# A change to a kernel

A Trainium2 kernel in Tile for eight cores. Each change is traced through the code before it is run; then its result is given, and at the end why.

## The inputs

From the reference program:

~~~python
kernel_name = 'mk_macaron_d1_jaxref_r8_2dfe1f'
_drawn_inputs = setup_float32
def setup_float32(seed: int=0):
    np.random.seed(seed)
    _w = jnp.asarray
    def _L0_attn_setup():
        import jax, jax.numpy as jnp
        import numpy as np
        HEADS = 16
        DIM_HEAD = 64
        SEG = 64
        THETA = 10000.0
        NEG_INF = -1e+30
        def _rotate_half(t):
            t2 = t.reshape(*t.shape[:-1], t.shape[-1] // 2, 2)
            return jnp.stack((-t2[..., 1], t2[..., 0]), axis=-1).reshape(t.shape)
        key = jax.random.key(0)
        ks = jax.random.split(key, 4)
        b, n, d = (2, 512, 128)
        dim_inner = HEADS * DIM_HEAD
        seq = jax.random.normal(ks[0], (b, n, d), dtype=jnp.float32)
        g_norm = jnp.ones((d,), dtype=jnp.float32)
        W_qkv = jax.random.normal(ks[1], (d, 3 * dim_inner), dtype=jnp.float32) * d ** (-0.5)
        W_out = jax.random.normal(ks[2], (dim_inner, d), dtype=jnp.float32) * dim_inner ** (-0.5)
        pm = jax.random.normal(ks[3], (2, HEADS, 16, DIM_HEAD), dtype=jnp.float32) * 0.02
        return {'seq': seq, 'g_norm': g_norm, 'W_qkv': W_qkv, 'W_out': W_out, 'pm': pm}
    _L0_attn_in = _L0_attn_setup()
    def _L0_ffn_setup():
        import jax, jax.numpy as jnp
        import numpy as np
        D_MODEL = 128
        N_EXPERTS = 8
        TOP_K = 2
        HIDDEN = 4 * D_MODEL
        key = jax.random.key(0)
        ks = jax.random.split(key, 6)
        B, S = (2, 256)
        x = jax.random.normal(ks[0], (B, S, D_MODEL), dtype=jnp.float32)
        shared_w1 = jax.random.normal(ks[1], (HIDDEN, D_MODEL), dtype=jnp.float32) * 0.02
        shared_w2 = jax.random.normal(ks[2], (D_MODEL, HIDDEN), dtype=jnp.float32) * 0.02
        experts_w1 = jax.random.normal(ks[3], (N_EXPERTS, HIDDEN, D_MODEL), dtype=jnp.float32) * 0.02
        experts_w2 = jax.random.normal(ks[4], (N_EXPERTS, D_MODEL, HIDDEN), dtype=jnp.float32) * 0.02
        gate_w = jax.random.normal(ks[5], (N_EXPERTS, D_MODEL), dtype=jnp.float32) * 0.02
        return {'x': x, 'shared_w1': shared_w1, 'shared_w2': shared_w2, 'experts_w1': experts_w1, 'experts_w2': experts_w2, 'gate_w': gate_w}
    _L0_ffn_in = _L0_ffn_setup()
    _d = {'L0_attn_seq': _L0_attn_in['seq'], 'L0_attn_g_norm': _L0_attn_in['g_norm'], 'L0_attn_W_qkv': _L0_attn_in['W_qkv'], 'L0_attn_W_out': _L0_attn_in['W_out'], 'L0_attn_pm': _L0_attn_in['pm'], 'L0_ffn_shared_w1': _L0_ffn_in['shared_w1'], 'L0_ffn_shared_w2': _L0_ffn_in['shared_w2'], 'L0_ffn_experts_w1': _L0_ffn_in['experts_w1'], 'L0_ffn_experts_w2': _L0_ffn_in['experts_w2'], 'L0_ffn_gate_w': _L0_ffn_in['gate_w']}
    _x0 = _d['L0_attn_seq']
    _d['L0_attn_seq'] = jax.random.normal(jax.random.fold_in(jax.random.key(0), 1), (8, 256, 128), dtype=_x0.dtype)
    del _x0
    return _d
def setup_float32(seed=0):
    import zlib
    import numpy as np
    out = dict(_drawn_inputs(seed))
    spreads = {'L0_attn_g_norm': (1.0, 0.2)}
    factors = {'L0_attn_pm': 31.897}
    for name, (base, spread) in spreads.items():
        noise = np.random.default_rng([zlib.crc32(name.encode()), seed]).standard_normal(out[name].shape)
        drawn = base * np.exp(spread * noise) if base else spread * noise
        out[name] = jnp.asarray(drawn.astype(out[name].dtype))
    for name, factor in factors.items():
        out[name] = (out[name] * factor).astype(out[name].dtype)
    return out
def setup_inputs():
    return {k: jnp.asarray(v).astype(jnp.bfloat16) for k, v in setup_float32(0).items()}
~~~

## The kernel

This version passes the check below.

~~~python
import numpy as np
import ml_dtypes
import concourse.bass as bass
import concourse.tile as tile
from concourse import mybir
BF = mybir.dt.bfloat16
F32 = mybir.dt.float32
AF = mybir.ActivationFunctionType
OP = mybir.AluOpType
AX = mybir.AxisListType
NEG = -1.0e30
BIG = 3.0e38
EPS_LN = 1e-5
EPS_RMS = float(np.finfo(np.float32).eps)
NWARM = 17
EPS_ATT = EPS_RMS * EPS_LN / (1.0 + EPS_RMS)
ALL = [list(range(8))]
def input_shard_spec():
    return {"L0_attn_seq": (("core_a", "core_b", "hbm"), None, None)}
def _consts():
    p = np.arange(128)
    c = p % 32
    t = np.arange(256)
    inv = 1.0 / (np.float32(10000.0) ** (np.arange(0, 64, 2, dtype=np.float32) / np.float32(64)))
    ang = t[None, :].astype(np.float32) * inv[c][:, None]
    cos, sin = np.cos(ang), np.sin(ang)
    i64 = np.arange(64)
    mask = np.where(i64[None, :] <= (p % 64)[:, None], 0.0, NEG)
    maskT = np.zeros((128, 64))
    maskT[64:] = np.where(i64[:, None] <= i64[None, :], 0.0, NEG)
    idd = np.concatenate([np.eye(64)] * 2)
    lsel = np.zeros((128, 4, 2, 64))
    psel = np.zeros((128, 2, 4, 16))
    dlt = np.zeros((128, 4))
    for seg in range(2):
        for h4 in range(4):
            for g in range(4):
                r = 32 * seg + h4 * 4 + g
                lsel[r, h4, seg] = -1.0
                psel[r, seg, h4] = -1.0
                dlt[r, g] = 1.0
    lsel[64:] = np.eye(64)[:, None, None, :]
    rt = np.zeros((128, 4, 64))
    rt[64:] = maskT[64:, None, :]
    hm = np.zeros((128, 8))
    sm = np.zeros((128, 2))
    for r in range(128):
        hm[r, r // 32] = 1.0
        hm[r, 4 + (r // 16) % 4] = 1.0
        sm[r, r // 64] = 1.0
    parts = [("ident", np.eye(128)), ("hm", hm), ("idd", idd), ("dlt", dlt), ("sm", sm), ("mask", mask), ("cos", cos), ("sin", sin),
             ("lsel", lsel.reshape(128, -1)), ("psel", psel.reshape(128, -1)), ("rt", rt.reshape(128, -1)), ("rt1", rt.reshape(128, -1))]
    off, o = {}, 0
    for n, a in parts:
        off[n] = (o, o + a.shape[1])
        o += a.shape[1]
    arr = np.concatenate([a for _, a in parts], axis=1).astype(ml_dtypes.bfloat16)
    return arr, off
def kernel(tc, ins, outs):
    nc = tc.nc
    with tc.tile_pool(name="w", bufs=1) as wp, tc.tile_pool(name="sb", bufs=1) as sb, \
            tc.tile_pool(name="wk", bufs=2) as wk:
        _body(nc, tc, ins, outs, wp, sb, wk)
def _body(nc, tc, ins, outs, wp, sb, wk):
    pp = tc.psum_pool(name="ps", bufs=1)
    ppool = pp.__enter__()
    ps = dict(n=0, h=[], y=[])
    def banks(h=None, y=None, hl="", yl=""):
        ps["h"], ps["y"] = h or ps["h"], y or ps["y"]
        ps["hl"], ps["yl"] = [int(c) for c in hl], [int(c) for c in yl]
    def bank(kind):
        if ps[kind + "l"]:
            return ps[kind + "l"].pop(0)
        ps[kind].append(ps[kind].pop(0))
        return ps[kind][-1]
    banks(hl="020020420420", yl="456" "6745" "67676767453")
    def ptile(shape, dt, b):
        ps["n"] += 1
        return ppool.tile(shape, dt, name=f"ps{ps['n']}", offset=2048 * b)
    def hps():
        return ptile([128, 2, 512], F32, bank("h"))
    def yps(shape=(128, 512), dt=F32):
        return ptile(list(shape), dt, bank("y"))
    arr, off = _consts()
    NA = off["hm"][1]
    cd = nc.inline_tensor(arr, name="kconst")
    xin = ins["L0_attn_seq"][0].rearrange("(c p) d -> p c d", p=128)
    xbf = sb.tile([128, 2, 128], BF, name="xbf")
    nc.sync.dma_start(out=xbf[:], in_=xin)
    warm = wp.tile([128, 256], BF, name="warm")
    nc.vector.memset(warm[:], 0.0)
    tiny = wp.tile([1, 8], F32, name="tiny")
    nc.scalar.activation(tiny[:, 0:1], warm[0:1, 0:1], AF.Silu)
    cst = wp.tile([128, arr.shape[1]], BF, name="cst")
    nc.scalar.dma_start(out=cst[:, 0:NA], in_=cd[:, 0:NA])
    def C(n, rows=slice(0, 128)):
        a, b = off[n]
        return cst[rows, a:b]
    ident = C("ident")
    gw = wp.tile([8, 128], BF, name="gw")
    nc.scalar.dma_start(out=gw[:], in_=ins["L0_ffn_gate_w"][:, :])
    gn = wp.tile([128, 1], BF, name="gn")
    nc.scalar.dma_start(out=gn[:], in_=ins["L0_attn_g_norm"].rearrange("(d o) -> d o", o=1))
    pmk = wp.tile([16, 1024], BF, name="pmk")
    nc.scalar.dma_start(out=pmk[:].rearrange("p (h d) -> p h d", d=64), in_=ins["L0_attn_pm"][0].rearrange("h p d -> p h d"))
    s1n = wp.tile([128, 4, 128], BF, name="s1n")
    nc.scalar.dma_start(out=s1n[:], in_=ins["L0_ffn_shared_w1"].rearrange("(p c) d -> p c d", c=4))
    s2n = wp.tile([128, 512], BF, name="s2n")
    nc.scalar.dma_start(out=s2n[:], in_=ins["L0_ffn_shared_w2"][:, :])
    w1T, w2T = [], []
    w1d = ins["L0_ffn_experts_w1"].rearrange("e h d -> (e h) d")
    w2d = ins["L0_ffn_experts_w2"].rearrange("e d h -> (e d) h")
    pmv = wp.tile([128, 4, 64], BF, name="pmv")
    def pm_loads():
        for s in range(2):
            nc.gpsimd.dma_start(out=pmv[64 * s:64 * s + 64], in_=ins["L0_attn_pm"][1].rearrange("(g h) p d -> (h p) g d", h=4))
    w1t, w2t = [], []
    for lo in range(0, 8, 2):
        w1t.append(wp.tile([128, 1, 1024], BF, name=f"w1_{lo}"))
        w2t.append(wp.tile([128, 4, 256], BF, name=f"w2_{lo}"))
        for r in range(2):
            w1T.append(lambda c, a=w1t[-1], r=r: a[:, 0, r * 512 + c * 128: r * 512 + c * 128 + 128])
            w2T.append(lambda c, b=w2t[-1], r=r: b[:, c, r * 128:(r + 1) * 128])
    for w, k in ((1, 0), (2, 0), (1, 1), (2, 1), (1, 2), (1, 3), (2, 2), (2, 3)):
        if w == 1:
            nc.sync.dma_start_transpose(out=w1t[k][:], in_=w1d[k * 1024:k * 1024 + 1024, :])
        else:
            nc.sync.dma_start_transpose(out=w2t[k][:], in_=w2d[k * 256:k * 256 + 256, :])
    sw1 = wp.tile([128, 4, 128], BF, name="sw1")
    sw2 = wp.tile([128, 4, 128], BF, name="sw2")
    w1T.append(lambda c: sw1[:, c, :])
    w2T.append(lambda c: sw2[:, c, :])
    wq = wp.tile([128, 3072], BF, name="wq")
    nc.sync.dma_start(out=wq[:, 0:2048], in_=ins["L0_attn_W_qkv"][:, 0:2048])
    nc.sync.dma_start(out=cst[:, NA:], in_=cd[:, NA:])
    nc.sync.dma_start(out=wq[:, 2048:3072], in_=ins["L0_attn_W_qkv"][:, 2048:3072])
    wo = wp.tile([128, 8, 128], BF, name="wo")
    nc.sync.dma_start(out=wo[:], in_=ins["L0_attn_W_out"].rearrange("(c p) d -> p c d", p=128))
    mhalf = wp.tile([128, 2], F32, name="mhalf")
    nc.gpsimd.memset(mhalf[:], -0.5)
    mv = wp.tile([128, 2, 8], F32, name="mv")
    nc.gpsimd.memset(mv[:], -BIG)
    lx = wp.tile([128, 2, 16], F32, name="lx")
    nc.gpsimd.memset(lx[:], -BIG)
    lsel, psel = C("lsel").rearrange("p (h j) -> p h j", j=128), C("psel")
    RT = [C(n).rearrange("p (g i) -> p g i", i=64) for n in ("rt", "rt1")]
    m2, vaug = [], []
    for T in range(2):
        c = wp.tile([128, 32], BF, name=f"m2_{T}")
        nc.gpsimd.memset(c[:], 0.0)
        m2.append(c)
        c = wp.tile([128, 16, 65], BF, name=f"vaug{T}")
        nc.gpsimd.memset(c[:, :, 64:65], 1.0)
        vaug.append(c)
    gwT = wp.tile([128, 8], BF, name="gwT")
    def ln_stats(xts, eps):
        n = len(xts)
        mvv = wk.tile([128, 2, 2], F32, name="bnag", tag="bnag")
        sts = []
        for xt in xts:
            st = wk.tile([128, 6], F32, name="bnst", tag="bnst")
            nc.vector.bn_stats(st[:], xt)
            sts.append(st)
        for i in range(n):
            nc.vector.bn_aggr(mvv[:, i], sts[i][:])
        rs = wk.tile([128, 2], F32, name="rs", tag="rs")
        nc.vector.tensor_scalar(mvv[:, 0:n, 1], mvv[:, 0:n, 1], scalar1=eps, scalar2=None, op0=OP.add)
        nc.gpsimd.tensor_tensor(rs[:, 0:n], mvv[:, 0:n, 1], mhalf[:, 0:n], OP.pow)
        return [(mvv[:, i], rs[:, i:i + 1]) for i in range(n)]
    def ln_xn(xt, mr):
        xn = wk.tile([128, 128], BF, name="xn", tag="xn")
        nc.vector.tensor_scalar(xn[:], xt, scalar1=mr[0][:, 0:1], scalar2=mr[1], op0=OP.subtract, op1=OP.mult)
        return xn
    def ln_tr(xn, big=False):
        if big:
            tp = hps()[:, 0, 0:64].bitcast(BF)
        else:
            tp = yps((128, 128), BF)[:]
        nc.tensor.transpose(tp, xn[:], ident)
        return tp
    def ln_evac(dst, tp, scale=None):
        if scale is None:
            nc.vector.tensor_copy(dst, tp)
        else:
            nc.vector.tensor_scalar(dst, tp, scalar1=scale, scalar2=None, op0=OP.mult)
    def gate_pe(xnTs):
        lp = yps()
        for i, x in enumerate(xnTs):
            nc.tensor.matmul(lp[:, i * 8:i * 8 + 8], x, gwT[:], start=True, stop=True, skip_group_check=True)
        return lp
    def gating(lp, Ts):
        n, t0 = len(Ts), Ts[0]
        L = lx[:, t0:t0 + n]
        nc.vector.tensor_copy(L[:, :, 0:8], lp[:, 0:8 * n].rearrange("p (n e) -> p n e", e=8))
        yield
        m8 = wk.tile([128, 2, 8], F32, name="m8", tag="m8")
        for i in range(n):
            nc.vector.max(m8[:, i], L[:, i, 0:8])
        d = wk.tile([128, 2], F32, name="gd", tag="gd")
        nc.gpsimd.tensor_tensor(d[:, 0:n], m8[:, 0:n, 0], m8[:, 0:n, 1], OP.subtract)
        w = wk.tile([128, 2, 8], F32, name="gw2", tag="gw2")
        for i in range(n):
            nc.gpsimd.tensor_scalar(w[:, i], L[:, i, 0:8], scalar1=m8[:, i, 0:1], scalar2=2.0, op0=OP.is_ge, op1=OP.mult)
        nc.gpsimd.tensor_scalar(w[:, 0:n], w[:, 0:n], scalar1=-1.0, scalar2=None, op0=OP.add)
        yield
        nc.vector.tensor_copy(mv[:, t0:t0 + n, 0:2], m8[:, 0:n, 0:2])
        yield
        L2 = wk.tile([128, 2, 16], F32, name="L2", tag="L2")
        for i in range(n):
            nc.vector.match_replace(out=L2[:, i], in_to_replace=mv[:, t0 + i], in_values=L[:, i], imm_value=BIG)
        q = wk.tile([128, 2, 8], F32, name="gq", tag="gq")
        nc.gpsimd.tensor_scalar(q[:, 0:n], L2[:, 0:n, 0:8], scalar1=1.0e38, scalar2=0.25, op0=OP.is_ge, op1=OP.mult)
        nc.gpsimd.tensor_tensor(w[:, 0:n], w[:, 0:n], q[:, 0:n], OP.mult)
        yield
        th = wk.tile([128, 2], F32, name="gp", tag="gp")
        nc.scalar.activation(th[:, 0:n], d[:, 0:n], AF.Tanh, scale=0.5)
        yield
        gt = wk.tile([128, 2, 8], F32, name="gt", tag="gt", bufs=3)
        for i in range(n):
            nc.vector.scalar_tensor_tensor(gt[:, i], w[:, i], th[:, i:i + 1], q[:, i], op0=OP.mult, op1=OP.add)
            gts[Ts[i]] = gt[:, i]
        yield
    def steps(g, n):
        for _ in range(n):
            next(g)
    GROUPS = [(0, 1), (2, 3), (8,), (4, 5), (6, 7)]
    def ffn_h(xnT, es, parts=1):
        n = 4 * len(es)
        hs = wk.tile([128, 8, 128], BF, name="hs", tag="hs", bufs=7)
        if parts == 1:
            hvs = [hps()[:].rearrange("p a (b t) -> p (a b) t", t=128)]
        else:
            b = bank("h")
            hvs = [ptile([128, 4, 128], F32, b + k)[:] for k in range(2)]
        m = n // parts
        for k, hv in enumerate(hvs):
            for i in range(m):
                j = k * m + i
                nc.tensor.matmul(hv[:, i, :], w1T[es[j // 4]](j % 4), xnT, start=True, stop=True)
            nc.scalar.activation(hs[:, k * m:k * m + m], hv[:, 0:m], AF.Silu)
        return hs
    def ffn_y(hs, es, gtf, src, acc, last=None, defer=None, accb=None):
        yp = yps()
        for k, e in enumerate(es):
            for c in range(4):
                nc.tensor.matmul(yp[:, k * 128:(k + 1) * 128], hs[:, k * 4 + c, :], w2T[e](c), start=(k == 0 and c == 0),
                                 stop=True, skip_group_check=True)
        def add(k, e):
            gt = gtf() if callable(gtf) else gtf
            y = yp[:, k * 128:(k + 1) * 128]
            if accb is not None and e % 2:
                if e == 1:
                    nc.vector.tensor_scalar(accb, y, scalar1=gt[:, e:e + 1], scalar2=None, op0=OP.mult)
                else:
                    nc.vector.scalar_tensor_tensor(accb, y, gt[:, e:e + 1], accb, op0=OP.mult, op1=OP.add)
                return
            if accb is not None and e == 8:
                nc.vector.scalar_tensor_tensor(acc, y, 0.5, acc, op0=OP.mult, op1=OP.add)
                nc.vector.tensor_tensor(last, acc, accb, OP.add)
                return
            o = last if (last is not None and e == es[-1]) else acc
            nc.vector.scalar_tensor_tensor(o, y, 0.5 if e == 8 else gt[:, e:e + 1], src if e == 0 else acc, op0=OP.mult, op1=OP.add)
        for k, e in enumerate(es):
            if defer is None:
                add(k, e)
            else:
                defer.append(lambda k=k, e=e: add(k, e))
    hmf = wp.tile([128, 8], F32, name="hmf")
    gnf = wp.tile([128, 1], F32, name="gnf")
    pk = wp.tile([128, 4, 2, 16], BF, name="pk")
    pkb = wp.tile([128, 8, 4, 16], BF, name="pkb")
    pmvb = wp.tile([128, 4, 4, 65], BF, name="pmvb")
    QK = [wp.tile([128, 4, 4, 2, 80], BF, name=f"QK{T}") for T in range(2)]
    pkv = pk[:].rearrange("p g e k -> p (g e) k")
    def consts0():
        pps = yps()
        for g in range(4):
            for e in range(2):
                nc.tensor.matmul(pps[:, (g * 2 + e) * 16:(g * 2 + e) * 16 + 16], pmk[:, g * 256 + e: (g + 1) * 256: 2],
                                 C("ident", slice(0, 16))[:, 0:16], start=True, stop=True)
        nc.vector.tensor_copy(pk[:].rearrange("p a b c -> p (a b c)"), pps[:, 0:128])
        nc.vector.tensor_copy(hmf[:], C("hm"))
    def consts1():
        pm_loads()
        for T in range(2):
            for s in range(2):
                nc.gpsimd.tensor_copy(QK[T][:, :, 2:4, s, 64:80], pk[:])
        for k in range(4):
            nc.gpsimd.tensor_copy(pmvb[:, k, :, 64], hmf[:, 4:8])
    def consts2():
        nc.vector.tensor_scalar(gnf[:], gn[:], scalar1=float((1.0 + EPS_RMS) ** -0.5), scalar2=None, op0=OP.mult)
        for h in range(4):
            nc.vector.tensor_scalar(pkb[:, :, h, :], pkv, scalar1=hmf[:, h:h + 1], scalar2=None, op0=OP.mult)
    def consts3(x, eng):
        eng.tensor_scalar(pmvb[:, :, x, 0:64], pmv[:], scalar1=hmf[:, 4 + x:5 + x], scalar2=None, op0=OP.mult)
    every = [sb.tile([128, 8, 128], BF, name=f"every{T}") for T in range(2)]
    o = outs[0].rearrange("r (c a b) d -> c r a (b d)", c=2, a=16)
    x3, x3b = ([sb.tile([128, 128], F32, name=f"x3{n}_{T}") for T in range(2)] for n in "ab")
    xfT = [sb.tile([128, 128], BF, name=f"xfT_{T}") for T in range(2)]
    yo = [sb.tile([128, 128], BF, name=f"yo{T}") for T in range(2)]
    xaT = [sb.tile([128, 128], BF, name=f"xaT{T}") for T in range(2)]
    x2 = [sb.tile([128, 128], F32, name=f"x2_{T}") for T in range(2)]
    st8 = [dict() for _ in range(2)]
    def qk_pe(T, u, split=False):
        if split:
            hvs = [yps()[:].rearrange("p (b t) -> p b t", t=128) for _ in range(2)]
        else:
            hp = hps()
            hvs = [hp[:, k].rearrange("p (b t) -> p b t", t=128) for k in range(2)]
        qs = wk.tile([128, 8, 128], BF, name="qs", tag="qs", bufs=3)
        st8[T]["qs", u] = qs
        for w in range(2):
            ra = wk.tile([128, 8, 128], BF, name=f"r{w}", tag=f"r{w}")
            st8[T]["r", u, w] = ra
        for k in range(2):
            g = 2 * u + k
            for j, (base, e) in enumerate(((0, 0), (0, 1), (1024, 0), (1024, 1))):
                nc.tensor.matmul(hvs[k][:, j, :], wq[:, base + g * 256 + e: base + (g + 1) * 256: 2], xaT[T][:], start=True, stop=True)
            if split:
                nc.scalar.copy(qs[:, 4 * k:4 * k + 4], hvs[k])
        if not split:
            nc.scalar.copy(qs[:], hp[:].rearrange("p a (b t) -> p (a b) t", t=128))
    def rope_mul(T, u, w, eng=None, part=(0, 8)):
        a, b = part
        cs = C(("cos", "sin")[w])[:, T * 128:(T + 1) * 128].unsqueeze(1).to_broadcast([128, b - a, 128])
        (eng or nc.vector).tensor_tensor(st8[T]["r", u, w][:, a:b], st8[T]["qs", u][:, a:b], cs, OP.mult)
    def rope_add(T, u, w, eng):
        dst = QK[T][:, 2 * u:2 * u + 2].rearrange("p g j s k -> p (g j) s k")[:, :, :, 0:64]
        a, b = (st8[T]["r", u, i][:].rearrange("p j (s k) -> p j s k", k=64) for i in range(2))
        eng.tensor_tensor(dst[:, w::2], a[:, w::2], b[:, 1 - w::2], OP.add if w else OP.subtract)
    def v_pe(T):
        for n in range(2):
            yp = yps()
            nc.tensor.matmul(yp[:], xaT[T][:], wq[:, 2048 + n * 512: 2048 + (n + 1) * 512], start=True, stop=True)
            nc.scalar.copy(vaug[T][:, 8 * n:8 * n + 8, 0:64], yp[:].rearrange("p (b d) -> p b d", d=64))
    def hd(pair, h4):
        return pair[h4 // 2][:, h4 % 2]
    def s_mask(T):
        pr = [hps(), hps()]
        st8[T]["s"] = pr
        for h4 in range(4):
            Sv = hd(pr, h4)[:, 0:320].rearrange("p (g k) -> p g k", k=80)
            nc.tensor.matmul(Sv[:, :, 0:64], ident, C("mask").unsqueeze(1).to_broadcast([128, 4, 64]), start=True, stop=True, skip_group_check=True)
    def s_main(T, u):
        pr = st8[T]["s"]
        for g in (2 * u, 2 * u + 1):
            for e in range(2):
                for h4 in range(4):
                    r = slice(32 * h4, 32 * h4 + 32)
                    Sv = hd(pr, h4)[:, 0:320].rearrange("p (g k) -> p g k", k=80)
                    for s in range(2):
                        nc.tensor.matmul(Sv[s * 64:s * 64 + 64, g, :], QK[T][r, g, e, s, 0:64], QK[T][r, g, 2 + e, s, :],
                                         start=False, stop=True, skip_group_check=True, tile_position=(32 * h4, 64 * s))
    def s_max(T, i):
        nc.vector.tensor_reduce(m2[T][:, 8 * i:8 * i + 8], st8[T]["s"][i][:, :, 0:320].rearrange("p a (g k) -> p a g k", k=80), AX.X, OP.max)
    def m_t(T):
        mt = yps()
        for s in range(2):
            nc.tensor.matmul(mt[32 * s:32 * s + 32, 0:64], m2[T][64 * s:64 * s + 64], C("idd")[64 * s:64 * s + 64], start=True, stop=True,
                             skip_group_check=True, tile_position=(64 * s, 32 * s))
        nc.vector.tensor_tensor(RT[T][0:64], mt[0:64, 0:64].unsqueeze(1).to_broadcast([64, 4, 64]),
                                C("dlt", slice(0, 64)).unsqueeze(2).to_broadcast([64, 4, 64]), OP.mult)
    def st_pk(T):
        avt = yps()
        st8[T]["ta"] = avt
        for g in range(4):
            for e in range(2):
                for s in range(2):
                    nc.tensor.matmul(avt[64 * s:64 * s + 64, g * 64:(g + 1) * 64], pkb[:, 2 * g + e].rearrange("p a b -> p (a b)"), QK[T][:, g, e, s, 0:64],
                                     start=(g == 0 and e == 0), stop=True, skip_group_check=True, tile_position=(0, 64 * s))
    def st_main(T, i):
        hp = hps()
        st8[T]["t", i] = hp
        for g in range(4):
            for e in range(2):
                for k in range(2):
                    r = slice(64 * i + 32 * k, 64 * i + 32 * k + 32)
                    for s in range(2):
                        nc.tensor.matmul(hp[s * 64:s * 64 + 64, k, g * 64:(g + 1) * 64], QK[T][r, g, 2 + e, s, 0:64], QK[T][r, g, e, s, 0:64],
                                         start=(g == 0 and e == 0), stop=True, skip_group_check=True, tile_position=(64 * i + 32 * k, 64 * s))
    def st_sub(T):
        nc.tensor.matmul(st8[T]["ta"][:, 0:256], psel, RT[T], start=False, stop=True, skip_group_check=True)
        for h4 in range(4):
            nc.tensor.matmul(st8[T]["t", h4 // 2][:, h4 % 2, 0:256], lsel[:, h4], RT[T], start=False, stop=True, skip_group_check=True)
    def exps(T):
        ex = wk.tile([128, 4, 256], BF, name="at", tag="at")
        apm = wk.tile([128, 256], BF, name="apm", tag="apm")
        nc.scalar.activation(apm[:], st8[T]["ta"][:, 0:256], AF.Exp, scale=0.125)
        for k in range(2):
            for i in range(2):
                nc.scalar.activation(ex[:, 2 * i:2 * i + 2, k * 128:k * 128 + 128], st8[T]["t", i][:, :, k * 128:k * 128 + 128], AF.Exp, scale=0.125)
        st8[T]["e"] = (ex, apm)
    def av_pe(T, i):
        ex, apm = st8[T]["e"]
        hp = hps()
        st8[T]["av", i] = hp
        for k in range(2):
            g = 2 * i + k
            for s in range(2):
                nc.tensor.matmul(hp[s * 64:s * 64 + 64, k, 0:260], apm[64 * s:64 * s + 64, g * 64:(g + 1) * 64],
                                 pmvb[64 * s:64 * s + 64, g].rearrange("p a b -> p (a b)"), start=True, stop=True,
                                 skip_group_check=True, tile_position=(64 * s, 64 * s))
        for k in range(2):
            g = 2 * i + k
            for h4 in range(4):
                for s in range(2):
                    nc.tensor.matmul(hp[s * 64:s * 64 + 64, k, h4 * 65:(h4 + 1) * 65], ex[s * 64:s * 64 + 64, h4, g * 64:(g + 1) * 64],
                                     vaug[T][s * 64:s * 64 + 64, 4 * g + h4, :], start=False, stop=True,
                                     skip_group_check=True, tile_position=(64 * s, 64 * s))
    def o_norm(T, gp):
        O = wk.tile([128, 8, 64], BF, name="O", tag="O", bufs=4)
        st8[T]["O", gp] = O
        v4 = st8[T]["av", gp][:, :, 0:260].rearrange("p a (h d) -> p a h d", d=65)
        rc = wk.tile([128, 2, 4], F32, name="rc", tag="rc")
        nc.vector.reciprocal(rc[:], v4[:, :, :, 64])
        nc.vector.tensor_tensor(O[:].rearrange("p (a h) d -> p a h d", h=4), v4[:, :, :, 0:64],
                                rc[:].unsqueeze(3).to_broadcast([128, 2, 4, 64]), OP.mult)
    def o_t(T, hf, eng=None):
        tp = yps((128, 4, 128), BF)
        ot = wk.tile([128, 4, 128], BF, name="ot", tag="ot", bufs=4)
        st8[T]["ot", hf] = ot
        Of = st8[T]["O", hf][:].rearrange("p g d -> p (g d)")
        for c in range(4):
            nc.tensor.transpose(tp[:, c, :], Of[:, c * 128:(c + 1) * 128], ident)
        if eng is None:
            nc.scalar.copy(ot[:], tp[:])
        else:
            eng.tensor_copy(ot[:], tp[:])
    def w_out(T, half):
        if half == 0:
            st8[T]["wp"] = yps()
        for c in range(4 * half, 4 * half + 4):
            nc.tensor.matmul(st8[T]["wp"][:, 0:128], st8[T]["ot", half][:, c % 4, :], wo[:, c, :], start=(c == 0), stop=(c == 7))
    def fill(n, w=256, dst=None, st=False):
        if dst is None:
            st = True
            dst = yps()[:, 0:w]
        for _ in range(n):
            nc.tensor.matmul(dst, warm[:, 0:128], warm[:, 0:w], start=st, stop=True, skip_group_check=True)
    E = mybir.EngineType
    gts = [None, None]
    x1 = [sb.tile([128, 128], F32, name=f"x1_{T}") for T in range(2)]
    xnT = [sb.tile([128, 128], BF, name=f"xnT_{T}") for T in range(2)]
    with tc.manual_schedule(engines={E.PE, E.Activation, E.DVE, E.Pool}):
        fill(16)
        mr = [ln_stats([xbf[:, T, :]], EPS_LN)[0] for T in range(2)]
        hq = [[], []]
        dfr = []
        def y1(T, k, defer=False):
            ffn_y(*hq[T][k], gts[T], xbf[:, T, :], x1[T][:], defer=dfr if defer else None)
        def h1(T, k):
            hq[T].append((ffn_h(xnT[T][:], GROUPS[k]), GROUPS[k]))
        gps = yps()
        nc.tensor.matmul(gps[:, 0:8], gw[:, :], C("ident", slice(0, 8))[:, 0:8], start=True, stop=True)
        xn = ln_xn(xbf[:, 0, :], mr[0])
        tp = ln_tr(xn, True)
        nc.vector.tensor_copy(gwT[:], gps[:, 0:8])
        ln_evac(xnT[0][:], tp)
        fill(4, 128)
        xn = ln_xn(xbf[:, 1, :], mr[1])
        h1(0, 0)
        ln_evac(xnT[1][:], ln_tr(xn, True))
        consts0()
        lps = gate_pe([xnT[T][:] for T in range(2)])
        ga = gating(lps, [0, 1])
        steps(ga, 3)
        h1(1, 0)
        swp = []
        for nat in (lambda c: s1n[:, c, :], lambda c: s2n[:, c::4]):
            tp = yps((128, 4, 128), BF)
            for c in range(4):
                nc.tensor.transpose(tp[:, c, :], nat(c), ident)
            swp.append(tp)
        nc.vector.tensor_copy(sw1[:], swp[0][:])
        steps(ga, 2)
        nc.vector.tensor_copy(sw2[:], swp[1][:])
        steps(ga, 1)
        h1(0, 1)
        h1(1, 1)
        y1(0, 0)
        h1(0, 2)
        y1(1, 0)
        h1(0, 3)
        y1(0, 1)
        consts1()
        consts2()
        h1(0, 4)
        h1(1, 2)
        y1(0, 2)
        y1(0, 3)
        h1(1, 3)
        y1(0, 4)
        mr0, = ln_stats([x1[0][:]], EPS_ATT)
        h1(1, 4)
        nc.scalar.activation(tiny[:, 1:2], hq[1][4][0][0:1, 7, 0:1], AF.Exp)
        y1(1, 1)
        y1(1, 2)
        xn0 = ln_xn(x1[0][:], mr0)
        dfr = []
        y1(1, 3, True)
        y1(1, 4, True)
        tp0 = ln_tr(xn0)
        dfr[0]()
        ln_evac(xaT[0][:], tp0, gnf[:, 0:1])
        for f in dfr[1:]:
            f()
        banks(hl="0204220" "4206" "20" "46" "0202020202", yl="67" "4" "76" "7" "6" "67" "4" "5" "6" "4" "7" "2" "4" "5" "6" "7" "4" "5" "6" "7" "4" "7" "5",
              h=[2, 0], y=[6, 7, 4, 5])
        mvv = wk.tile([128, 2, 2], F32, name="bnag", tag="bnag")
        st = wk.tile([128, 6], F32, name="bnst", tag="bnst")
        rs = wk.tile([128, 2], F32, name="rs", tag="rs")
        nc.vector.bn_stats(st[:], x1[1][:])
        qk_pe(0, 0, split=True)
        qk_pe(0, 1)
        spare = ptile([128, 256], F32, 5)
        fill(3, dst=spare[:], st=True)
        rope_mul(0, 0, 0, part=(0, 4))
        nc.vector.bn_aggr(mvv[:, 0], st[:])
        rope_mul(0, 0, 1, part=(0, 4))
        nc.vector.tensor_scalar(mvv[:, 0:1, 1], mvv[:, 0:1, 1], scalar1=EPS_ATT, scalar2=None, op0=OP.add)
        nc.gpsimd.tensor_tensor(rs[:, 0:1], mvv[:, 0:1, 1], mhalf[:, 0:1], OP.pow)
        rope_mul(0, 0, 0, part=(4, 8))
        rope_mul(0, 0, 1, part=(4, 8))
        xn1 = ln_xn(x1[1][:], (mvv[:, 0], rs[:, 0:1]))
        fill(2, dst=spare[:], st=True)
        tp1 = ln_tr(xn1)
        fill(3, dst=spare[:], st=True)
        nc.scalar.activation(xaT[1][:], tp1, AF.Copy, scale=gnf[:, 0:1])
        rope_add(0, 0, 0, nc.gpsimd)
        rope_add(0, 0, 1, nc.vector)
        qk_pe(1, 0)
        s_mask(0)
        v_pe(0)
        rope_mul(0, 1, 0)
        rope_mul(0, 1, 1)
        rope_mul(1, 0, 1, eng=nc.gpsimd)
        rope_add(0, 1, 0, nc.vector)
        rope_add(0, 1, 1, nc.vector)
        for k in range(4):
            consts3(k, nc.vector)
        s_main(0, 0)
        fill(3, 192, dst=st8[0]["s"][0][:, 0, 320:512])
        s_main(0, 1)
        qk_pe(1, 1)
        st_pk(0)
        rope_mul(1, 0, 0)
        rope_add(1, 0, 0, nc.gpsimd)
        rope_add(1, 0, 1, nc.gpsimd)
        s_max(0, 0)
        s_max(0, 1)
        st_main(0, 0)
        m_t(0)
        st_main(0, 1)
        st_sub(0)
        exps(0)
        rope_mul(1, 1, 0)
        rope_mul(1, 1, 1)
        rope_add(1, 1, 1, nc.vector)
        rope_add(1, 1, 0, nc.vector)
        v_pe(1)
        av_pe(0, 0)
        s_mask(1)
        s_main(1, 0)
        s_main(1, 1)
        o_norm(0, 0)
        av_pe(0, 1)
        s_max(1, 0)
        o_t(0, 0)
        o_norm(0, 1)
        s_max(1, 1)
        st_main(1, 0)
        st_pk(1)
        o_t(0, 1)
        w_out(0, 0)
        m_t(1)
        st_main(1, 1)
        w_out(0, 1)
        st_sub(1)
        nc.vector.tensor_tensor(x2[0][:], st8[0]["wp"][:, 0:128], x1[0][:], OP.add)
        exps(1)
        nc.scalar.activation(tiny[:, 2:3], st8[1]["e"][0][0:1, 3, 255:256], AF.Silu)
        mr0, = ln_stats([x2[0][:]], EPS_LN)
        xn0 = ln_xn(x2[0][:], mr0)
        ccm = tc.collective(replica_groups=ALL, shared_outs=[every[0][:], every[1][:]], sems=2)
        cc = ccm.__enter__()
        hq = [[], []]
        LATE = [(0, 1), (2, 3), (4, 5), (6, 7), (8,)]
        def h2(T, k, parts=1):
            hq[T].append((ffn_h(xfT[T][:], LATE[k], parts), LATE[k]))
        def y2(T, k, defer=None):
            ffn_y(*hq[T][k], lambda: gts[T], x2[T][:], x3[T][:], last=yo[T][:] if k == 4 else None, defer=defer, accb=x3b[T][:])
        dy = []
        def flush(n=100):
            for f in dy[:n]:
                f()
            del dy[:n]
        av_pe(1, 0)
        av_pe(1, 1)
        tp0 = ln_tr(xn0)
        ln_evac(xfT[0][:], tp0)
        o_norm(1, 0)
        h2(0, 0, 2)
        o_norm(1, 1)
        h2(0, 1)
        o_t(1, 0, nc.vector)
        o_t(1, 1, nc.vector)
        lp = gate_pe([xfT[0][:]])
        ga = gating(lp, [0])
        steps(ga, 3)
        h2(0, 2)
        w_out(1, 0)
        steps(ga, 2)
        w_out(1, 1)
        nc.vector.tensor_tensor(x2[1][:], st8[1]["wp"][:, 0:128], x1[1][:], OP.add)
        mr1, = ln_stats([x2[1][:]], EPS_LN)
        steps(ga, 1)
        h2(0, 3)
        y2(0, 0, dy)
        h2(0, 4)
        flush(2)
        xn1 = ln_xn(x2[1][:], mr1)
        y2(0, 1, dy)
        flush(1)
        y2(0, 2, dy)
        tp1 = ln_tr(xn1)
        ln_evac(xfT[1][:], tp1)
        y2(0, 3, dy)
        lp = gate_pe([xfT[1][:]])
        h2(1, 0, 2)
        ga = gating(lp, [1])
        for _ in range(4):
            steps(ga, 1)
            flush(1)
        steps(ga, 1)
        h2(1, 1)
        flush(1)
        steps(ga, 1)
        flush()
        y2(0, 4)
        inc0 = cc.remote_dma_broadcast_einops(every[0][:], yo[0][:], remote_sem=cc.sems[0], repeat="R (a b) f -> S (R a) b f", sizes=dict(a=16))
        h2(1, 2)
        y2(1, 0)
        h2(1, 3)
        y2(1, 1)
        h2(1, 4)
        y2(1, 2)
        y2(1, 3)
        y2(1, 4)
        inc1 = cc.remote_dma_broadcast_einops(every[1][:], yo[1][:], remote_sem=cc.sems[1], repeat="R (a b) f -> S (R a) b f", sizes=dict(a=16))
        cc.wait_inc(cc.sems[0], inc0, acquire=[every[0][:]])
        nc.sync.dma_start(out=o[0], in_=every[0][:].rearrange("q b f -> q (b f)"))
        cc.wait_inc(cc.sems[1], inc1, acquire=[every[1][:]])
        nc.sync.dma_start(out=o[1], in_=every[1][:].rearrange("q b f -> q (b f)"))
        ccm.__exit__(None, None, None)
        pp.__exit__(None, None, None)
~~~

## The check

Each version is built for the chip and then run in the instruction-level simulator with its race detector on. The run must end, and the outputs must be finite and agree with the reference within bounds. A version can fail by a data race, a semaphore race, a deadlock, NaN or inf, wrong values, a read of memory that it has not written, or a refusal by the build. The simulator fills memory that was never written with NaN and refuses most reads of bytes that still belong to an earlier tile. Tile gives a tile its slot at its first write; tiles of one tag take their slots in the order in which the code first writes them, while other ready work may be reordered; a deadlock over slots is found when the kernel is built.

## Change 1, to the kernel above

~~~diff
--- before.py
+++ after.py
@@ -504,7 +504,7 @@
         ln_evac(xaT[0][:], tp0, gnf[:, 0:1])
         for f in dfr[1:]:
             f()
-        banks(hl="0204220" "4206" "20" "46" "0202020202", yl="67" "4" "76" "7" "6" "67" "4" "5" "6" "4" "7" "2" "4" "5" "6" "7" "4" "5" "6" "7" "4" "7" "5",
+        banks(hl="0042220" "4206" "20" "46" "0202020202", yl="67" "67" "2" "7" "6" "67" "4" "5" "6" "4" "7" "2" "4" "5" "6" "7" "4" "5" "6" "7" "4" "7" "5",
               h=[2, 0], y=[6, 7, 4, 5])
         mvv = wk.tile([128, 2, 2], F32, name="bnag", tag="bnag")
         st = wk.tile([128, 6], F32, name="bnst", tag="bnst")
@@ -512,8 +512,10 @@
         nc.vector.bn_stats(st[:], x1[1][:])
         qk_pe(0, 0, split=True)
         qk_pe(0, 1)
-        spare = ptile([128, 256], F32, 5)
-        fill(3, dst=spare[:], st=True)
+        v_pe(0)
+        spare = ptile([128, 256], F32, 3)
+        fill(2, dst=spare[:], st=True)
+        s_mask(0)
         rope_mul(0, 0, 0, part=(0, 4))
         nc.vector.bn_aggr(mvv[:, 0], st[:])
         rope_mul(0, 0, 1, part=(0, 4))
@@ -529,25 +531,23 @@
         rope_add(0, 0, 0, nc.gpsimd)
         rope_add(0, 0, 1, nc.vector)
         qk_pe(1, 0)
-        s_mask(0)
-        v_pe(0)
         rope_mul(0, 1, 0)
         rope_mul(0, 1, 1)
         rope_mul(1, 0, 1, eng=nc.gpsimd)
         rope_add(0, 1, 0, nc.vector)
         rope_add(0, 1, 1, nc.vector)
-        for k in range(4):
-            consts3(k, nc.vector)
+        rope_mul(1, 0, 0)
         s_main(0, 0)
         fill(3, 192, dst=st8[0]["s"][0][:, 0, 320:512])
         s_main(0, 1)
         qk_pe(1, 1)
         st_pk(0)
-        rope_mul(1, 0, 0)
         rope_add(1, 0, 0, nc.gpsimd)
         rope_add(1, 0, 1, nc.gpsimd)
         s_max(0, 0)
         s_max(0, 1)
+        for k in range(4):
+            consts3(k, nc.vector)
         st_main(0, 0)
         m_t(0)
         st_main(0, 1)
~~~

### Trace

1. The hunks.
- `banks(...)`: `hl` starts "0042220" instead of "0204220". `yl` starts "67" "67" "2" "7" "6" instead of "67" "4" "76" "7" "6".
- After `qk_pe(0, 1)`: `v_pe(0)` is added, `spare` moves from PSUM bank 5 to bank 3, its first fill drops from 3 to 2, and `s_mask(0)` is added.
- After `qk_pe(1, 0)`: the old `s_mask(0)` and `v_pe(0)` go, and `rope_mul(1, 0, 0)` takes the place of the `consts3` loop (tag `r0`, `pmvb`).
- The old `rope_mul(1, 0, 0)` goes, and the `consts3` loop lands after `s_max(0, 1)`.

2. Do the strings still match the new call order? An `hps` tile is 2×512 fp32, so it takes banks b and b+1.
- h pops: `qk_pe(0,1)` 0; `s_mask(0)` 0 and 4; `qk_pe(1,0)` 2; `qk_pe(1,1)` 2; `st_main(0,0)` 2; `st_main(0,1)` 0.
- y pops: split `qk_pe(0,0)` 6, 7; `v_pe(0)` 6, 7; `ln_tr(xn1)` 2; `st_pk(0)` 7; `m_t(0)` 6.
- Seven h and seven y pops both before and after, so every later call keeps its old bank.

3. What held these banks before? The previous string ends "...7453": `y1(1,3)` in 4, `y1(1,4)` in 5, `ln_tr(xn0)` in 3. Bank 3's reader is `ln_evac(xaT[0][:], tp0, ...)`, and `qk_pe(0,0)` needs `xaT[0]`, so that read is over before the spare fills. Banks 4 and 5 are read by the deferred adds, flushed by `for f in dfr[1:]` earlier in the code. The mask tile there waits for DVE adds that depend on nothing later.

4. Can `v_pe(0)` stall PE for ever? Its first matmul needs bank 6, freed by ACT's first half-copy into `qs`; the second needs bank 7, freed by the other half-copy. Both copies precede the `vaug` copies on ACT and need only `qk_pe(0,0)`. Its inputs are `xaT[0]` and `wq[:, 2048:3072]`, a DMA issued much earlier. No cycle forms.

5. `s_mask(0)` takes banks 0/1 after `nc.scalar.copy(qs[:], ...)` of `qk_pe(0,1)`. That copy stands on ACT ahead of the `vaug` copies, so PE's wait is met. Mask constants come from the `cst[:, NA:]` load, traced earlier.

6. The mask tiles now live longer. Could something clear their bits or overwrite them before `s_main`? The Trainium skill's PSUM page says a `first_mm` matmul clears bits over its whole bank in the written quadrants. The matmuls in between are the spare fills (bank 3), the transpose (bank 2) and `qk_pe(1,0)` (banks 2/3). None touches 0, 1, 4 or 5. So `start=False` in `s_main` still adds on columns 0:64 and overwrites 64:80, and the fill at 320:512 finds clear bits as well.

7. Do spare and `tp1` collide with `qk_pe(1,0)`? The spare's last use is `fill(3, dst=spare[:], st=True)`, and `tp1` is last read by the ACT write of `xaT[1]`. Both precede `qk_pe(1,0)` in code, and that call reads `xaT[1]` anyway. Its tile covers two earlier tiles, both already finishable. There is no live overlap: 3 and 2 against mask 0, 1, 4, 5 and v 6, 7.

8. Later tiles: `qk_pe(1,1)` in 2/3 waits for the `qs` copy of `qk_pe(1,0)`; `st_pk` in 7 and `m_t` in 6 wait for the `vaug` copies; `st_main(0,0)` in 2 waits for the copy of `qk_pe(1,1)`; `st_main(0,1)` in 0 waits for `s_max(0,0)`. All these readers come earlier in the code.

9. Tag `r0`, two slots: first writes run (0,0), (0,1), (1,0), (1,1), the same order as before. The moved (1,0) needs (0,0) freed by the two `rope_add(0,0,·)` calls, which precede it and do not need it. Its input `qs` of (1,0) is written by ACT after `qk_pe(1,0)`, and no link in that chain needs a later DVE instruction. Tag `qs` has three slots; the fourth tile waits for the `rope_mul(0,0,·)` calls, long issued. On Pool, `rope_add(1,0,0)` still follows both muls.

10. `consts3` reads `pmv` and `hmf` and writes `pmvb`. The only reader is `av_pe`, which comes after `exps(0)` in the code, still past the move. `m_t(0)`'s DVE product follows it and is not needed by `consts3`. The operands and engines are unchanged.

11. Weighing: the riskiest new access is the early mask in banks 0/1 and 4/5, which has to survive until `s_main`. It is closed by `spare = ptile([128, 256], F32, 3)` together with the "2" in `yl`, which move the spare and `tp1` out of 5 and 4. No fault was met, and the arithmetic is the same as before, so the forecast is a pass.

Verdict before the run: it passes the check (chance of passing: 94 in 100).

### Result

The version passed the check.

## Why change 1 passed

A near version deadlocked:

~~~text
concourse.bass_interp.DeadlockException: Deadlock detected!
Tile ps37_559 (needed by I-561, InstMatmult from kernel.py::343) is waiting for a slot of tag 'offset=4096 bytes=4096 bufs=1 align_bytes=32' of pool 'ps' (bufs=1); live tiles on the bytes of that tag's free slots: ps36_556.
If tiles on the same bytes must be live at the same time, give one of them other bytes, for example with offset= or a larger ring window.
Core 0, ins I-562, InstMatmult from kernel.py::343 deadlocked waiting for instruction I-561, InstMatmult from kernel.py::343 to start in instruction I-562
[cut]
~~~

From that version to this one:

~~~diff
--- before.py
+++ after.py
@@ -505,5 +505,5 @@
         for f in dfr[1:]:
             f()
-        banks(hl="0204220" "4206" "20" "46" "0202020202", yl="67" "67" "2" "7" "6" "67" "4" "5" "6" "4" "7" "2" "4" "5" "6" "7" "4" "5" "6" "7" "4" "7" "5",
+        banks(hl="0042220" "4206" "20" "46" "0202020202", yl="67" "67" "2" "7" "6" "67" "4" "5" "6" "4" "7" "2" "4" "5" "6" "7" "4" "5" "6" "7" "4" "7" "5",
               h=[2, 0], y=[6, 7, 4, 5])
         mvv = wk.tile([128, 2, 2], F32, name="bnag", tag="bnag")
~~~

The weakest place is the early `s_mask(0)`, written between the first and the later fills of `spare`. `spare = ptile([128, 256], F32, 3)` is bank 3. It is written by `fill(2, dst=spare[:], st=True)` before `s_mask(0)` and again by two fills after it. A mask tile from `hps()` covers two banks, so it must avoid bank 3.

The string "0042220" gives `qk_pe(0, 1)` bank 0 and the mask pair banks 0 and 4, that is 0/1 and 4/5. `qk_pe(1, 0)` first takes 2/3 after the last spare fill.

In the near version "0204220" gives the mask pair 2 and 0. Its first tile needs 2/3: `offset=4096 bytes=4096` is 2048*2 and two banks. `ptile` numbers its tiles in the order of the calls: counted through the code, `spare` is the 36th and the first mask tile the 37th, so the live ps36_556 is `spare` and ps37_559 is that mask tile. The mask matmul waits for `spare` to be released, while the later spare fills stand behind it in PE's code order under `manual_schedule`. The slot never frees. The rule, from the message: tiles live together need different bytes. That build gives no program, so nothing reaches a chip.

The trace in hindsight. Step 7 decided it, with step 2's pops: "3 and 2 against mask 0, 1, 4, 5" is the separation that the near version lacks. Recounted, both strings serve seven h pops and seven y pops before the later calls, and the mask pair gets 0 and 4. Step 11 credits the spare's move and the "2" in `yl`; the reordered `hl`, recorded in step 2, is equally needed. Step 3 leaves out `dfr[0]()`, which runs the first of the four deferred adds before the loop over `dfr[1:]`; it too is earlier in the code. The pass settles the slot waits of steps 4, 5, 8 and 9 for the build and the simulator; the chip was not run.

To carry over. When a call that takes PSUM banks from an ordered list moves earlier, recount the pops and check each two-bank tile against every tile still written later in the code. A scratch tile stays live until its last fill.
